# A change to a kernel

A Trainium2 kernel in Tile. Each change is traced through the code before it is run; then its result is given, and at the end why.

## The reference

~~~python
import numpy as np
import jax
import jax.numpy as jnp
def _softmax(x, axis=-1):
    return jax.nn.softmax(x, axis=axis)
def _gelu(x):
    return jax.nn.gelu(x, approximate=True)
def _silu(x):
    return jax.nn.silu(x)
def _sigmoid(x):
    return jax.nn.sigmoid(x)
def _layernorm(x, axis=-1, eps=1e-05):
    m = jnp.mean(x, axis=axis, keepdims=True)
    v = jnp.var(x, axis=axis, keepdims=True)
    return (x - m) / jnp.sqrt(v + eps)
def _scatter_add(tgt, idx, src, axis=0):
    return tgt.at[idx].add(src)
def _segment_sum(src, seg, n):
    return jax.ops.segment_sum(src, seg, n)
kernel_name = 'mk_gnn_preln_d1_gnn_r8_4bba0d'
def setup_inputs(seed: int=0):
    np.random.seed(seed)
    _w = jnp.asarray
    def _rec_inputs():
        import jax
        import jax.numpy as jnp
        _gk = jax.random.key(seed)
        x = -0.000202 + 1 * jax.random.normal(jax.random.fold_in(_gk, 1), (12500, 128), jnp.float32)
        src = jax.random.randint(jax.random.fold_in(_gk, 2), (400000,), 0, 12500, jnp.int32)
        dst = jnp.minimum((12500 * jax.random.uniform(jax.random.fold_in(_gk, 3), (400000,)) ** 2.0).astype(jnp.int32), 99999)
        _o = jnp.argsort(dst, stable=True)
        src = src[_o]
        dst = dst[_o]
        edge_attr_20 = jax.random.uniform(jax.random.fold_in(_gk, 12), (400000, 20), jnp.float32, 0.0, 1)
        edge_weight = jax.random.uniform(jax.random.fold_in(_gk, 13), (400000,), jnp.float32, 0.0, 0.999998)
        return (x, src, dst, edge_attr_20, edge_weight)
    x, src, dst, edge_attr_20, edge_weight = _rec_inputs()
    def _L0_gnn_setup():
        import jax, jax.numpy as jnp
        import numpy as np
        from jax.scipy.special import erf
        N_NODES = 6250
        N_EDGES = 100000
        N_BASIS = 128
        N_RBF = 20
        N_FILT = 128
        def smu(x, alpha=0.01, mu=2.5):
            return ((1 + alpha) * x + (1 - alpha) * x * erf(mu * (1 - alpha) * x)) / 2
        key = jax.random.key(seed)
        ks = jax.random.split(key, 16)
        x = jax.random.normal(ks[0], (N_NODES, N_BASIS), dtype=jnp.float32)
        f_ij = jax.random.uniform(ks[1], (N_EDGES, N_RBF), dtype=jnp.float32)
        rcut_ij = jax.random.uniform(ks[2], (N_EDGES,), dtype=jnp.float32)
        idx_i = jnp.sort(jax.random.randint(ks[3], (N_EDGES,), 0, N_NODES))
        idx_j = jax.random.randint(ks[4], (N_EDGES,), 0, N_NODES)
        s = lambda n: 1.0 / np.sqrt(n)
        W_in2f = jax.random.normal(ks[5], (N_FILT, N_BASIS), dtype=jnp.float32) * s(N_BASIS)
        W_f1 = jax.random.normal(ks[6], (N_FILT, N_RBF), dtype=jnp.float32) * s(N_RBF)
        b_f1 = jnp.zeros((N_FILT,), jnp.float32)
        W_f2 = jax.random.normal(ks[7], (N_FILT, N_FILT), dtype=jnp.float32) * s(N_FILT)
        b_f2 = jnp.zeros((N_FILT,), jnp.float32)
        W_o1 = jax.random.normal(ks[8], (N_BASIS, N_FILT), dtype=jnp.float32) * s(N_FILT)
        b_o1 = jnp.zeros((N_BASIS,), jnp.float32)
        W_o2 = jax.random.normal(ks[9], (N_BASIS, N_BASIS), dtype=jnp.float32) * s(N_BASIS)
        b_o2 = jnp.zeros((N_BASIS,), jnp.float32)
        return dict(x=x, f_ij=f_ij, rcut_ij=rcut_ij, idx_i=idx_i, idx_j=idx_j, W_in2f=W_in2f, W_f1=W_f1, b_f1=b_f1, W_f2=W_f2, b_f2=b_f2, W_o1=W_o1, b_o1=b_o1, W_o2=W_o2, b_o2=b_o2)
    _L0_gnn_all = _L0_gnn_setup()
    _L0_gnn_in = {k: v for k, v in _L0_gnn_all.items() if k in ('W_in2f', 'W_f1', 'b_f1', 'W_f2', 'b_f2', 'W_o1', 'b_o1', 'W_o2', 'b_o2')}
    del _L0_gnn_all
    return {'x': x, 'src': src, 'dst': dst, 'edge_attr_20': edge_attr_20, 'edge_weight': edge_weight, 'L0_gnn_W_in2f': _L0_gnn_in['W_in2f'], 'L0_gnn_W_f1': _L0_gnn_in['W_f1'], 'L0_gnn_b_f1': _L0_gnn_in['b_f1'], 'L0_gnn_W_f2': _L0_gnn_in['W_f2'], 'L0_gnn_b_f2': _L0_gnn_in['b_f2'], 'L0_gnn_W_o1': _L0_gnn_in['W_o1'], 'L0_gnn_b_o1': _L0_gnn_in['b_o1'], 'L0_gnn_W_o2': _L0_gnn_in['W_o2'], 'L0_gnn_b_o2': _L0_gnn_in['b_o2']}
def reference(x, src, dst, edge_attr_20, edge_weight, L0_gnn_W_in2f, L0_gnn_W_f1, L0_gnn_b_f1, L0_gnn_W_f2, L0_gnn_b_f2, L0_gnn_W_o1, L0_gnn_b_o1, L0_gnn_W_o2, L0_gnn_b_o2):
    import jax
    import jax.numpy as jnp
    def _L0_gnn_ref(x, f_ij, rcut_ij, idx_i, idx_j, W_in2f, W_f1, b_f1, W_f2, b_f2, W_o1, b_o1, W_o2, b_o2):
        import jax, jax.numpy as jnp
        import numpy as np
        from jax.scipy.special import erf
        N_NODES = 6250
        N_EDGES = 100000
        N_BASIS = 128
        N_RBF = 20
        N_FILT = 128
        def smu(x, alpha=0.01, mu=2.5):
            return ((1 + alpha) * x + (1 - alpha) * x * erf(mu * (1 - alpha) * x)) / 2
        h = x @ W_in2f.T
        Wij = smu(f_ij @ W_f1.T + b_f1) @ W_f2.T + b_f2
        Wij = Wij * rcut_ij[:, None]
        x_ij = h[idx_j] * Wij
        agg = jax.ops.segment_sum(x_ij, idx_i, num_segments=h.shape[0])
        out = smu(agg @ W_o1.T + b_o1) @ W_o2.T + b_o2
        return out
    h = jnp.maximum(_layernorm(x, axis=-1), 0.0)
    x = x + _L0_gnn_ref(h, edge_attr_20, edge_weight, src, dst, L0_gnn_W_in2f, L0_gnn_W_f1, L0_gnn_b_f1, L0_gnn_W_f2, L0_gnn_b_f2, L0_gnn_W_o1, L0_gnn_b_o1, L0_gnn_W_o2, L0_gnn_b_o2)
    return x
_drawn_inputs = setup_inputs
def setup_inputs(seed=0):
    import zlib
    import numpy as np
    out = dict(_drawn_inputs(seed))
    spreads = {'L0_gnn_b_f1': (0.0, 0.1),
     'L0_gnn_b_f2': (0.0, 0.1),
     'L0_gnn_b_o1': (0.0, 0.1),
     'L0_gnn_b_o2': (0.0, 0.1)}
    factors = {}
    for name, (base, spread) in spreads.items():
        noise = np.random.default_rng([zlib.crc32(name.encode()), seed]).standard_normal(out[name].shape)
        drawn = base * np.exp(spread * noise) if base else spread * noise
        out[name] = jnp.asarray(drawn.astype(out[name].dtype))
    for name, factor in factors.items():
        out[name] = (out[name] * factor).astype(out[name].dtype)
    return out
~~~

## The kernel

This version passes the check below. Parts that the changes do not touch are left out, as marked.

~~~python
import math
from contextlib import ExitStack
import concourse.bass as bass
import concourse.tile as tile
from concourse import mybir
from concourse._compat import with_exitstack
from concourse.masks import make_identity
F32 = mybir.dt.float32
BF = mybir.dt.bfloat16
I32 = mybir.dt.int32
F16 = mybir.dt.float16
U8 = mybir.dt.uint8
# ... lines 13 to 16 left out
PSUM = bass.MemoryType.PSUM
P = 128
EPS = 1e-5
ALPHA, MU = 0.01, 2.5
ZS = MU * (1.0 - ALPHA) * math.sqrt(2.0)
GC = (1.0 - ALPHA) / ZS
LIN = ALPHA / GC
SUP = 8
# ... lines 25 to 35 stand in the diff
SIGMA = 4.6
ROW = P + 1
BIG = 2047.0
ZP = 128
ROUND = 12582912.0
NOBIN_ROW = float(1 << 17)
# ... lines 42 to 61 left out
):
    nc = tc.nc
    N, D = x.shape
    R, E = f_t.shape
    NT = E // P
# ... lines 67 to 73 left out
    sups = chunks(NT, SUP)
    NS = len(sups)
    PER = SUP // GRP
    NG = (NT + GRP - 1) // GRP
# ... lines 78 to 85 left out
    EPOCHS = len(eps_of)
    CAP, ZMIN = [], []
    for a, n in eps_of:
        last_groups = UNPAIRED / (SUP // GRP)
        paired = n - last_groups if 0 < len(CAP) < len(eps_of) - 1 else 0
        if not CAP:
            paired = max(0, n - last_groups - FIRST_PAIRED / (SUP // GRP))
        late_one = len(CAP) >= len(eps_of) - SENT_LAST
        every = LATE_OF[1] / LATE_OF[0] if late_one else EVERY[len(CAP)]
        if late_one and paired:
            paired = n - LATE_FREE / (SUP // GRP)
        mean = (n + WIDER * paired / every) * SUP * P * P / N
        dev = SIGMA * math.sqrt((n + 2 * WIDER * paired / every) * SUP * P * P / N)
        CAP.append(math.ceil((mean + dev) / P) * P)
        ZMIN.append(max(0, math.floor((n * SUP * P * P / N - dev) / ZP) * ZP) if len(ZMIN) < BUFS else 0)
# ... lines 101 to 104 left out
    assert all(NB * c + P + max(CAP) + 2 * int(BIG) < NOBIN_ROW and c < BIG - 1 for c in CAP)
    const = ctx.enter_context(tc.tile_pool(name="const", bufs=1))
    dram = ctx.enter_context(tc.tile_pool(name="dram", bufs=1, space=bass.MemoryType.DRAM))
    HEAD = 4
    h_dram = dram.tile([N + P, 3 * D], BF, name="h_dram")
# ... lines 110 to 116 stand in the diff
    tab = dram.tile([N + P, D], F32, name="tab")
    NEWS = 20
    BATCH = 6
    STACK = 6 * R
    w_parts = dram.tile([2 * (STACK + 3), P], BF, name="w_parts")
    f_parts = dram.tile([STACK * (NS - NEWS), SUP * P], BF, name="f_parts")
# ... lines 123 to 132 left out
    def rows_in_thirds():
        nc.vector.tensor_scalar(prow, pcol, float(WIN), -float(WIN), op0=ALU.is_ge, op1=ALU.mult)
        nc.vector.tensor_add(prow, prow, pcol)
        nc.vector.tensor_scalar(late, pcol, float(2 * WIN), -float(WIN), op0=ALU.is_ge, op1=ALU.mult)
        nc.vector.tensor_add(prow, prow, late)
        nc.vector.tensor_scalar(nrow, prow, -1.0, None, op0=ALU.mult)
# ... lines 139 to 148 left out
    def early_constants():
# ... lines 150 to 152 left out
        nc.vector.tensor_scalar(lift, ident, BIG, None, op0=ALU.mult)
        nc.vector.scalar_tensor_tensor(tri, irow, pcol, lift, op0=ALU.is_gt, op1=ALU.add)
        nc.vector.tensor_scalar(pneg, pcol, -1.0, None, op0=ALU.mult)
        nc.vector.memset(bad, 0.0)
# ... lines 157 to 159 left out
    bad = const.tile([P, 5 + 2 * EPOCHS], F32, name="bad")
    lh = const.tile([P, 2, NC], F32, name="lh")
    EARLY = eps_of[-SENT_LAST][0]
    kept_tile = EARLY * SUP
    ix_kept = const.tile([P, NT - kept_tile], I32, name="ix_kept")
    kept_rows = dram.tile([P, NT - kept_tile, ROW], F32, name="kept_rows")
    assert NB <= 256
    hi_w, lo_w = [const.tile([P, -(-NT // 4) * 4], U8, name=name) for name in ("hi_b", "lo_b")]
    hi_b, lo_b = hi_w[:, 0:NT], lo_w[:, 0:NT]
# ... lines 169 to 177 left out
    mark = const.tile([P, GRP], F32, name="mark")
# ... lines 179 to 184 left out
    shift = const.tile([P, 1], F32, name="shift")
# ... lines 186 to 217 left out
    def rows_of_h(b, n, xn, xt, left, hs, psum):
# ... lines 219 to 222 left out
        def normed():
            for j in range(n):
                nc.scalar.activation(xn[:, j], x_sb[:, b + j, :], AF.Identity, scale=rstd[:, b + j:b + j + 1],
                                     bias=down[:, b + j:b + j + 1])
# ... lines 227 to 239 left out
        def first_copy():
            nc.scalar.activation(hs[:, :n, 0, :], kept[0][:, :n], AF.Copy)
        def first_rest():
            nc.vector.tensor_sub(left[:, :n], kept[0][:, :n], hs[:, :n, 0, :])
        def second_copy():
            nc.scalar.activation(hs[:, :n, 1, :], left[:, :n], AF.Copy)
# ... lines 246 to 251 left out
        def written():
            for to in (h_dram, h_head)[:1 + (b < HEAD)]:
                nc.sync.dma_start(to[b * P:(b + n) * P, :].rearrange("(b p) d -> p b d", p=P),
                                  hs[:, :n].rearrange("p n k d -> p n (k d)"))
        kept = [None]
# ... lines 257 to 274 left out
    def half(unit, po, ge):
        w = width(unit)
        nc.tensor.matmul(po[:, :w], w_o1, agg[:, unit[0] * P:unit[0] * P + w], start=True, stop=True)
        nc.scalar.activation(ge[:, :w], po[:, :w], AF.Gelu, scale=ZS / LIN, bias=bz)
    def bent(unit, po, ge, sm):
        w = width(unit)
        nc.vector.tensor_add(sm[:, :w], po[:, :w], ge[:, :w])
# ... lines 282 to 285 left out
    def stored(unit, py, xr, ys, queue):
        b, n, rows = unit
        nc.vector.tensor_add(ys[:rows, :n], py[:rows, :n], xr[:rows, :n, :])
        if rows == P:
            queue.dma_start(bin_rows(out, b, n), ys[:, :n])
        else:
            queue.dma_start(out[b * P:N, :], ys[:rows, 0])
# ... lines 293 to 299 stand in the diff
        marks = ps1.tile([P, GRP * P], F32, name="irow_ps")
        irow_ps = marks[:, 0:P]
        bins_ps = marks[:, (GRP - 1) * P:(GRP - 1) * P + NB // 2]
        mark_at = (0, P, 2 * P, P)
        NF = 3
        fbufs = [ld.tile([P, SUP * P], F32, name=f"f{i}", bufs=1) for i in range(NF)]
        def fill(i, engine):
            engine.memset(fbufs[i], 1.0)
        FEW = 10 * SUP
        def parts_tile():
            return edge.tile([P, GRP, 3, D], BF, name="hs")
# ... lines 311 to 313 left out
        def bank(name):
            banks.append(banks.pop(0))
            return ps1.tile([P, GRP, P], F32, name=banks[-1])
        def whole_bins(to, sf, si):
            nc.vector.tensor_copy(sf, si)
            rounded(to, sf, si.bitcast(F32))
        def rounded(to, sf, between):
            nc.vector.tensor_scalar(between, sf, 1.0 / P, -(P - 1) / (2.0 * P), op0=ALU.mult, op1=ALU.add)
            nc.vector.tensor_scalar(between, between, ROUND, None, op0=ALU.add)
            nc.vector.tensor_scalar(to, between, -ROUND, None, op0=ALU.add)
        def head_of(c, bank=bank):
            a, n = c * CH, min(CH, NT - c * CH)
            s0, m = a // GRP, (n + GRP - 1) // GRP
            rw = rowp.tile([P, ROWS, ROW], F32, name="rw").rearrange("p q r -> p (q r)")
# ... lines 328 to 332 left out
            kept = [None]
# ... lines 334 to 346 left out
            def spread():
                pb = kept[0] = bank("pb")
# ... lines 349 to 405 left out
        nc.scalar.activation(irow_ps, irow, AF.Copy)
# ... lines 407 to 409 left out
        nc.gpsimd.dma_start(h_dram[NB * P:N + P, :], zero[:N + P - NB * P, 0:3 * D // 2].bitcast(BF))
# ... lines 411 to 429 left out
        groups = [(t0 + a, g) for t0, nt in sups for a, g in chunks(nt, GRP)]
        flow, rest_of = [], list(range(EARLY, NS))
        start, gap = eps_of[1][0], (eps_of[5][0] - eps_of[1][0]) // (NS - EARLY)
        for s in range(EARLY):
            flow.append(s)
            if s >= start and (s - start) % gap == gap - 1 and rest_of:
                flow.append(rest_of.pop(0))
        flow += rest_of
        place_of = {s: i for i, s in enumerate(flow)}
        seq = [s * PER + i for s in flow for i in range(PER) if s * PER + i < NG]
        def at(p):
            return seq[p] if p < len(seq) else NG
# ... lines 442 to 446 left out
        paired, host, wanting, since_pair = {}, {}, [], 0
        ends_of = [(a + n) * PER - 1 for a, n in eps_of]
        for p, g in enumerate(seq):
            if g // PER >= EARLY:
                continue
# ... lines 452 to 458 stand in the diff
            elif wanting and p >= wanting[0][0] + 5:
                host[g] = wanting.pop(0)[1]
                assert k == epoch[host[g] // PER]
        assert not wanting
        LATE_END = eps_of[-1][0] * PER - 1
        late_pairs = [g for g in range(EARLY * PER + 2, LATE_END - 3) if (g - EARLY * PER) % LATE_OF[1] >= LATE_OF[1] - LATE_OF[0]]
        pair_no = {g: i for i, g in enumerate(list(paired) + late_pairs)}
# ... lines 466 to 471 left out
        assert len(late_pairs) * GRP <= NB
        late_keys = mv.rearrange("p b s -> p (b s)")[:, NB:NB + len(late_pairs) * GRP].rearrange("p (g j) -> p g j", j=GRP)
        so_end = const.tile([P, NB], F16, name="so_end")
        def load(s):
            if s >= NS:
                return
            t0, nt = sups[s]
            e0, n = t0 * P, nt * P
            if place_of[s] >= NEWS:
                i = place_of[s] - NEWS
                whole = fbufs[(NEWS + i // 2) % NF].bitcast(BF)
                if i % 2 == 0 and i < 2 * NF:
                    nc.vector.memset(whole[96:P, :], 1.0)
                fb = whole[:, i % 2 * SUP * P:(i % 2 + 1) * SUP * P]
# ... lines 486 to 496 left out
        def targets(s):
            t0, nt = sups[s]
            e0, n = t0 * P, nt * P
            rb = ld.tile([P, SUP * P], U8, name="rbc", bufs=3)
            nc.sync.dma_start(rb[:, :n], rel_dram[:, e0:e0 + n].to_broadcast([P, n]))
            loaded[s] += (rb,)
            if s < FEW // SUP:
# ... lines 504 to 506 left out
        def window(s):
            hw = ld.tile([P, PER, D], BF, name="hw")
# ... lines 509 to 515 left out
        def pick_part(g):
# ... lines 517 to 520 left out
                onehot[s] = edge.tile([P, SUP * P], BF, name="oh", bufs=3)
            o, n = i * GRP * P, groups[g][1] * P
            oh = onehot[s][:, o:o + n]
# ... lines 524 to 539 left out
        def double(s, engine):
# ... lines 541 to 543 left out
            to = doubled[s] = cnt.tile([P, SUP, 2], F16, name="ed")
# ... lines 545 to 562 left out
            return cnt.tile([P, GRP * P], F32, name="hic", bufs=2)
        def places_of_counts(g, n):
            kept = s_of(g) >= EARLY
# ... lines 566 to 617 left out
        def count(g):
# ... lines 619 to 641 left out
            if g + 1 == BY:
# ... lines 643 to 646 left out
                nc.vector.tensor_scalar(bad[:, 3:4], mm[:, 0:1], float(ZMIN[0]), None, op0=ALU.is_gt)
            if (g + 1 in first or g + 1 == NG) and g != LATE_END:
                limits_of(epoch[g // PER], after)
        def limits_of(k, after):
# ... lines 651 to 656 left out
                nc.vector.tensor_scalar(bad[:, i:i + 1], mm[:, 0:1], float(CAP[k]), None, op0=ALU.is_gt)
                nc.vector.tensor_scalar(bad[:, i + 1:i + 2], mm[:, 1:2], float(ZMIN[k]), None, op0=ALU.is_lt)
        def read(g):
            if g >= NG:
                return
            n = groups[g][1] + (g in host)
            pc, sl = counts.pop(g)
            nc.vector.tensor_reduce(sl[:, :n], pc[:, :n], op=ALU.max, axis=AX.X)
            slots[g] = sl
        def number(g):
# ... lines 667 to 669 left out
            t0, hic = begins[k]
            if s_of(g) < EARLY:
                ix = cnt.tile([P, GRP + 1], I32, name="ix", bufs=12)
            else:
                ix = ix_kept[:, t - kept_tile:t - kept_tile + n]
            sl = slots.pop(g)
            taken[g] = ix
            if g in pair_no:
                key = cnt.tile([P, GRP], F32, name="key") if g in paired else late_keys[:, late_pairs.index(g)]
                nc.vector.scalar_tensor_tensor(key, sl[:, :n], BIG + CAP[k] - 2, hic[:, t - t0:t - t0 + n],
                                               op0=ALU.min, op1=ALU.add)
                keys_of[g] = key
                if g not in paired:
                    nc.scalar.activation(ix[:, :2], key[:, :2], AF.Copy)
                return
            nc.vector.scalar_tensor_tensor(ix[:, :n], sl[:, :n], BIG + CAP[k] - 1, hic[:, t - t0:t - t0 + n],
                                           op0=ALU.min, op1=ALU.add)
# ... lines 687 to 693 stand in the diff
                nc.tensor.transpose(kt[:, j * P:(j + 1) * P], keys_of[g][:, j:j + 1].to_broadcast([P, P]), ident)
            matched[g] = kt
        def match(g):
            kt, key = matched[g], keys_of.pop(g)
            pp = edge.tile([P, 6 * P], F32, name="mt", bufs=2)
            for i in range(2):
                nc.vector.scalar_tensor_tensor(pp[:, i * 2 * P:(i + 1) * 2 * P].rearrange("p (j e) -> p j e", j=2),
                                               kt[:, :2 * P].rearrange("p (j e) -> p j e", j=2), key[:, 2 + i:3 + i],
                                               onesb.unsqueeze(1).to_broadcast([P, 2, P]),
                                               op0=ALU.is_equal, op1=ALU.mult, accum_out=met_of(g, i))
            matched[g] = (kt, pp)
        def rank_left(g):
            kt = matched[g][0]
# ... lines 707 to 709 left out
        def place_left(g):
            kt, pp = matched[g]
            at_ = cnt.tile([P, 2], F32, name="at")
            nc.vector.tensor_tensor(at_, spot, kt[:, 2 * P:2 * P + 2], op=ALU.subtract)
            nc.vector.tensor_tensor(pp[:, 4 * P:].rearrange("p (j e) -> p j e", j=2),
                                    irow_ps.unsqueeze(1).to_broadcast([P, 2, P]),
                                    at_.unsqueeze(2).to_broadcast([P, 2, P]), op=ALU.is_equal)
        left_at = {}
        def number_left(g):
# ... lines 719 to 731 stand in the diff
        def late_left(g):
            i = late_pairs.index(g) % LATE_LEFTS
            if len(late_lefts) <= i // 3:
                late_lefts.append(edge.tile([P, GRP * P], F32, name="ge"))
            o = i % 3 * (ROW + 1)
            return late_lefts[i // 3][:, o:o + ROW + 1]
        LATE_LEFTS = 6
        def take_pairs(g):
            po, ms, k = matched.pop(g), mixed[g], epoch[s_of(g)]
            lt = cnt.tile([P, ROW + 1], F32, name="lt", bufs=6) if g in paired else late_left(g)
# ... lines 742 to 748 stand in the diff
        def new(g):
            return place_of[s_of(g)] >= NEWS
        def by_edge(g):
            return new(g) and s_of(g) < EARLY
        def hide(g):
# ... lines 754 to 758 left out
            pu_names.append(pu_names.pop(0))
            nc.tensor.matmul(pu[:, :n], w1s if new(g) else w_f1, loaded[g // PER][0][:, o:o + n], start=True, stop=True)
            units_of[g] = pu
        def bend(g):
# ... lines 763 to 765 left out
            ge = edge.tile([P, GRP * P], F32, name="ge")
            nc.scalar.activation(ge[:, :n], units_of[g][:, :n], AF.Gelu, scale=ZS)
            hidden[g] = ge
        def smooth(g):
            if g >= NG:
                return
            if new(g):
                units_of.pop(g)
                return
            n = groups[g][1] * P
            sm = edge.tile([P, GRP * P], F32, name="sm", bufs=3)
            nc.vector.scalar_tensor_tensor(sm[:, :n], units_of.pop(g)[:, :n], LIN, hidden[g][:, :n],
                                           op0=ALU.mult, op1=ALU.add)
            hidden[g] = sm
        rows_of = {}
        def gather(g):
# ... lines 782 to 785 left out
            oh, hw = onehot[g // PER], loaded[g // PER][2]
            ph = ps1.tile([P, GRP * P], F32, name="ph")
            if by_edge(g):
                for j in range(groups[g][1]):
                    a = o + j * P
                    nc.tensor.matmul(ph[:, j * P:(j + 1) * P], oh[:3 * WIN, a:a + P], hw[:3 * WIN, g % PER, :],
# ... lines 792 to 794 left out
            if g // PER < FEW // SUP:
                for q in range(3):
                    nc.tensor.matmul(ph[:, :n], hw[:, q * D:(q + 1) * D], oh[:, o:o + n], start=(q == 0), stop=(q == 2))
            else:
                nc.tensor.matmul(ph[:, :n], hw[:3 * WIN, g % PER, :], oh[:3 * WIN, o:o + n], start=True, stop=True)
            rows_of[g] = ph
        def take(g):
# ... lines 802 to 804 left out
            hg = edge.tile([P, GRP * P], F32, name="hg")
            if by_edge(g):
                t = groups[g][0]
                for j in range(groups[g][1]):
                    nc.scalar.activation(hg[:, j * P:(j + 1) * P], rows_of[g][:, j * P:(j + 1) * P], AF.Copy,
                                         scale=w_sb[:, t + j:t + j + 1])
                rows_of[g] = hg
                return
            nc.scalar.activation(hg[:, :n], rows_of[g][:, :n], AF.Copy)
            rows_of[g] = hg
        pws = {}
        def weigh(g):
# ... lines 817 to 819 left out
            pw = ps1.tile([P, GRP * P], F32, name="pw")
            pws[g] = pw
            if not new(g):
                nc.tensor.matmul(pw[:, :n], w_f2, hidden.pop(g)[:, :n], start=True, stop=True)
                return
            ge, fb, o = hidden.pop(g), loaded[g // PER][0], g % PER * GRP * P
            if not by_edge(g):
                nc.tensor.matmul(pw[:, :n], w_f2, ge[:, :n], start=True, stop=False)
                nc.tensor.matmul(pw[:, :n], wls, fb[:, o:o + n], start=False, stop=True)
                return
            for a in range(0, n, P):
                nc.tensor.matmul(pw[:, a:a + P], ge[:, a:a + P], w_f2, start=(a == 0), stop=False, skip_group_check=True)
            for a in range(0, n, P):
# ... lines 833 to 863 stand in the diff
                mixed[g] = ms
                return
            mt = edge.tile([P, 6 * P], F32, name="mt", bufs=2)[:, :GRP * P]
            if new(g):
                nc.vector.tensor_tensor(mt[:, :n], pws.pop(g)[:, :n], rows_of.pop(g)[:, :n], op=ALU.mult)
                mixed[g] = mt
                return
            nc.vector.scalar_tensor_tensor(mt[:, :n], pws.pop(g)[:, :n], b2, rows_of.pop(g)[:, :n],
                                           op0=ALU.add, op1=ALU.mult)
            mixed[g] = mt
        def turn(g):
# ... lines 875 to 878 left out
            mt = mixed.pop(g)
            for j in range(n):
                if s_of(g) < EARLY:
                    nc.tensor.transpose(pt[:, j, :], mt[:, j * P:(j + 1) * P], ident)
                else:
                    nc.tensor.matmul(pt[:, j, :], mt[:, j * P:(j + 1) * P], w_o1, start=True, stop=True)
            mixed[g] = pt
        def send(g):
            if by_edge(g):
# ... lines 888 to 894 stand in the diff
                nc.scalar.activation(ms[:, j, 0:P], pt[:, j], AF.Copy, scale=w_sb[:, t + j:t + j + 1])
            if s_of(g) >= EARLY:
                nc.scalar.dma_start(kept_rows[:, t - kept_tile:t - kept_tile + n, :], ms[:, :n, :])
                return
            scatter(g, ms)
        def places_in(g, ms):
            t, n = groups[g]
            m = epoch[s_of(g)] // BUFS
            if m:
                nc.scalar.activation(ms[:, :n, P], lo_b[:, t:t + n], AF.Identity, bias=mark[:, m:m + 1])
            else:
                nc.scalar.activation(ms[:, :n, P], lo_b[:, t:t + n], AF.Copy)
        def scatter(g, ms):
# ... lines 908 to 919 stand in the diff
                k = epoch[g // PER]
                i = nc.gpsimd.indirect_dma_start(
                    out=(wide if g in host or g in pair_no else bufs)[k][:, :],
                    out_offset=bass.IndirectOffsetOnAxis(ap=ix, axis=0), in_=rows, in_offset=None)
                apart(i, f"slots{k}", f"slots{k}")
                if g < BY:
                    apart(i, "cleared", "filled")
# ... lines 927 to 934 left out
        def behind(k, c, n):
            i = order_of[k].index(c) + n
            return order_of[k][i] if i < len(order_of[k]) else None
        def fetch(k, c):
# ... lines 939 to 942 left out
            rw = rowp.tile([P, ROWS, ROW], F32, name="rw")
# ... lines 944 to 986 left out
        def fold():
            dst = plain.pop(0)
            w = dst.shape[1]
            po = ps1.tile([P, GRP * P], F32, name=("pu", "ph")[len(folded) % 2])
# ... lines 991 to 1022 left out
        LEFT = 24
        def few_places():
            nc.vector.scalar_tensor_tensor(lo_b[:, 0:FEW], hi_b[:, 0:FEW], -float(P), ssf, op0=ALU.mult, op1=ALU.add)
        def other_starts():
            m = tiles_of(0)
            nc.vector.tensor_scalar(begins[0][1][:, FEW:m], hi_b[:, FEW:m], float(CAP[0]), -BIG, op0=ALU.mult, op1=ALU.add)
# ... lines 1029 to 1038 left out
        def single_bank(name):
            return ps1.tile([P, GRP, P], F32, name=name)
        onehot[0] = edge.tile([P, SUP * P], BF, name="oh", bufs=3)
        loaded[0] = (fbufs[0], None, h_first.rearrange("p b k d -> p (b k d)"))
        pu, pw, ph, pt = [ps1.tile([P, GRP * P], F32, name=name) for name in ("pu", "pw", "ph", "pt")]
# ... lines 1044 to 1050 stand in the diff
            0, 1, *[rw[:, j * GRP:(j + 1) * GRP, 0:P] for j in range(3)], h_first,
            lambda name: {"pt": pt, "ph": ph}[name].rearrange("p (j e) -> p j e", j=GRP))
        spin = bank("pb")
        def idle(n):
            for _ in range(n):
# ... lines 1056 to 1060 left out
        def smooth_cut(o, w):
            nc.vector.scalar_tensor_tensor(sm[:, o:o + w], pu[:, o:o + w], LIN, ge[:, o:o + w], op0=ALU.mult, op1=ALU.add)
# ... lines 1063 to 1065 left out
        def take_cut(o, w):
            nc.scalar.activation(hg[:, o:o + w], ph[:, o:o + w], AF.Copy)
        def weigh_cut(o, w):
            nc.tensor.matmul(pw[:, o:o + w], w_f2, sm[:, o:o + w], start=True, stop=True)
        def mix_cut(o, w):
            nc.vector.scalar_tensor_tensor(mt[:, o:o + w], pw[:, o:o + w], b2, hg[:, o:o + w], op0=ALU.add, op1=ALU.mult)
        def turn_tile(j):
            nc.tensor.transpose(pt[:, j * P:(j + 1) * P], mt[:, j * P:(j + 1) * P], ident)
        def send_tile(j, ix):
            nc.scalar.activation(ms[:, j, 0:P], pt[:, j * P:(j + 1) * P], AF.Copy, scale=w_sb[:, j:j + 1])
            scatter_tile(0, ms, ix, j)
# ... lines 1077 to 1079 left out
        stats(edge, 0)
        nc.scalar.activation(rstd[:, 0:1], mv[:, 0:1, 1], AF.Sqrt, bias=eps)
# ... lines 1082 to 1085 left out
        for b in range(1, HEAD):
            stats(edge, b)
        nc.tensor.transpose(pw[:FEW, 0:P], dsf, ident)
        spread_tiles(0, pb0, 0, 1)
        turned()
        nc.scalar.activation(few, pw[:FEW, 0:P], AF.Copy)
# ... lines 1092 to 1096 left out
        nc.scalar.activation(rstd[:, 1:HEAD], mv[:, 1:HEAD, 1], AF.Sqrt, bias=eps)
# ... lines 1098 to 1109 left out
        nc.scalar.activation(w_f2, w_f2, AF.Copy, scale=GC)
# ... lines 1111 to 1345 left out
        HALF = SUP * P // 2
        def splitting(s0, c, h, early_one):
# ... lines 1348 to 1372 left out
            def kept_away():
                to = f_parts[(s0 - NEWS) * STACK:(s0 - NEWS + c) * STACK, h * HALF:(h + 1) * HALF]
                to = to.rearrange("(r x) e -> r x e", x=6)
# ... lines 1376 to 1482 left out
        assert not todo and by_edge(seq[-1])
        pu_names[:] = ["pu"]
        wanted = units
        def homes():
# ... lines 1487 to 1497 left out
            for name in ("hg", "sm", "hg", "sm", "sm"):
                yield edge.tile([P, GRP * P], F32, name=name, bufs=3 if name == "sm" else 2)
            yield zero[:, 0:GRP * P]
            yield edge.tile([P, 6 * P], F32, name="mt", bufs=2)[:, :GRP * P]
# ... lines 1502 to 1508 left out
        def biased(n):
            if 0 <= n < len(wanted):
                with_bias(*rows_got[n], nc.vector)
        back = {}
# ... lines 1513 to 1532 stand in the diff
            for a, b, at_ in ((0, n, met), (n, len(pair_no), more_met)):
                by_pair = at_[:, :2 * (b - a)].rearrange("p (g i) -> p g i", i=2)
                for i in range(2):
                    nc.tensor.matmul(few_met[:, a:b], ones_h, by_pair[:, :, i], start=(i == 0), stop=(i == 1))
# ... lines 1537 to 1543 stand in the diff
            nc.vector.tensor_scalar(bad[:, 0:1], ends[:, 0:1], 0.0, None, op0=ALU.is_lt)
            nc.vector.tensor_scalar(bad[:, 1:2], ends[:, 1:2], float(WIN - 1), None, op0=ALU.is_gt)
            bs = const.tile([P, 1], F32, name="bs")
            nc.vector.tensor_reduce(bs, bad, op=ALU.add, axis=AX.X)
            pn = ps1.tile([P, GRP * P], F32, name="pc")[:, 0:1]
# ... lines 1549 to 1552 left out
        since, of_left, ranks = [so_end], {}, {}
        def count_left(g):
            i = late_pairs.index(g)
            so = rings[1][:, i % 8]
            rows_of_bins(epoch[s_of(g)])
            nc.vector.scalar_tensor_tensor(so, bin_row, left_of[g][1], since[0], op0=ALU.is_equal, op1=ALU.add)
# ... lines 1559 to 1563 left out
        def place_of_left(g):
            k = epoch[s_of(g)]
            pc, sl = of_left.pop(g)
            nc.vector.tensor_reduce(sl[:, 0:1], pc[:, 0], op=ALU.max, axis=AX.X)
            ix = ranks[g] = cnt.tile([P, GRP + 1], I32, name="ix", bufs=12)
            nc.vector.scalar_tensor_tensor(ix[:, 0:1], sl[:, 0:1], BIG + CAP[k] - 1, left_of[g][1],
                                           op0=ALU.min, op1=ALU.add)
        g1 = EARLY * PER
# ... lines 1572 to 1576 left out
        for g in range(g1, NG):
            k = chores(g)
            refill(g + AHEAD_OF)
            if g + 2 in late_pairs:
                spread_keys(g + 2)
                match(g + 2)
            if g + 1 in late_pairs:
                permute(g + 1)
# ... lines 1585 to 1591 stand in the diff
                place_left(g + 2)
            if g - 1 in late_pairs:
                place_of_left(g - 1)
            if g in late_pairs:
                number_left(g)
# ... lines 1597 to 1613 left out
                latest[name] = rowp.tile(shape, F32, name=name, **({"bufs": 2} if name == "se" else {}))
            return latest[name][:, i % 3 * GRP:i % 3 * GRP + units[i][1]]
        def fetch_unit(i):
            if i < len(units):
                b, n, _ = units[i]
                rw = thirds["rw"][i] = third("rw", i, [P, ROWS, ROW])
# ... lines 1620 to 1628 left out
        def summed_up(i):
            n, rw, se = units[i][1], thirds["rw"].pop(i), thirds["se"].pop(i)
# ... lines 1631 to 1635 left out
        def bend_unit(i):
            w = width(units[i])
            ge = edge.tile([P, GRP * P], F32, name="ge")
            nc.scalar.activation(ge[:, :w], part_of(units[i]), AF.Gelu, scale=ZS / LIN, bias=bz)
            sm = bent_of[i] = edge.tile([P, SUP * P], BF, name="oh", bufs=3).bitcast(F32)
            engine = nc.gpsimd if units[i][1] == GRP else nc.vector
            engine.tensor_add(sm[:, :w], part_of(units[i]), ge[:, :w])
        def rest_unit(i):
            if 0 <= i < len(units):
                out_of[i] = ps1.tile([P, GRP, P], F32, name=("pu", "ph", "pw", "pt")[i % 4])
                rest(units[i], bent_of.pop(i), out_of[i])
        def store_unit(i):
            if not 0 <= i < len(units):
# ... lines 1649 to 1655 stand in the diff
                nc.gpsimd.tensor_add(ys, ys, xr)
                nc.sync.dma_start(bin_rows(out, b, n), ys)
            else:
                stored(unit, py, xr, ys, nc.sync)
        for i in range(4 * 3):
# ... lines 1661 to 1679 left out
    with tc.If(flag > 0):
        with tc.tile_pool(name="gl", bufs=1) as gl, tc.tile_pool(name="gps", bufs=1, space=PSUM) as gps:
# ... lines 1682 to 1688 left out
            nc.vector.tensor_scalar(drop, pcol, float(N), None, op0=ALU.add)
            before = gl.tile([P, P], F32, name="before")
            nc.vector.tensor_scalar(before, irow, pcol, None, op0=ALU.is_lt)
            fb = gl.tile([R + 1, P], F32, name="gfb")
            nc.vector.memset(fb, 1.0)
            with tc.For_i(0, NT, 1) as t:
# ... lines 1695 to 1701 left out
                h3 = gl.tile([P, 3 * D], BF, name="gh3")
# ... lines 1703 to 1705 left out
                hg = gl.tile([P, D], F32, name="ghg")
# ... lines 1707 to 1726 left out
                pw = gps.tile([P, P], F32, name="gpw")
                nc.tensor.matmul(pw, onesb[0:1], b2row, start=True, stop=False)
                nc.tensor.matmul(pw, sm, w_f2, start=False, stop=True)
                ms = gl.tile([P, P], F32, name="gms")
# ... lines 1731 to 1738 left out
                ix = gl.tile([P, 1], I32, name="gix")
# ... lines 1740 to 1752 left out
        with tc.tile_pool(name="gfin", bufs=1) as fin, tc.tile_pool(name="gfps", bufs=1, space=PSUM) as fps:
            for unit in units:
                xr, ys = fin.tile([P, GRP, P], F32, name="xr"), fin.tile([P, GRP, P], F32, name="ys")
                ge, sm = fin.tile([P, GRP * P], F32, name="fge"), fin.tile([P, GRP * P], F32, name="fsm")
                po, py = fps.tile([P, GRP * P], F32, name="gpo"), fps.tile([P, GRP, P], F32, name="gpy")
# ... lines 1758 to 1800 left out
~~~

## The check

Each version is built for the chip and then run in the instruction-level simulator with its race detector on. The run must end, and the outputs must be finite and agree with the reference within bounds. A version can fail by a data race, a semaphore race, a deadlock, NaN or inf, wrong values, a read of memory that it has not written, or a refusal by the build. The simulator fills memory that was never written with NaN and refuses most reads of bytes that still belong to an earlier tile. Tile gives a tile its slot at its first write; tiles of one tag take their slots in the order in which the code first writes them, while other ready work may be reordered; a deadlock over slots is found when the kernel is built.

## Change 1, to the kernel above

~~~diff
--- before.py
+++ after.py
@@ -25,11 +25,12 @@
 GRP = 4
 WIN = 42
 PARTS = (59, 58, 58, 58, 47, 37, 27, 24, 16, 7)
-EVERY = (3,) + (2.5,) * 7
+EVERY = (3,) * 5 + (2.5,) * 3
 UNPAIRED = 10
 FIRST_PAIRED = 50
-LATE_OF = 2, 3
+LATE_OF = 1, 3
 LATE_FREE = 6
+LEFT = 112
 WIDER = 0.17
 SENT_LAST = 2
 BUFS = 3
@@ -110,7 +111,7 @@
     h_head = dram.tile([HEAD * P, 3 * D], BF, name="h_head")
     rel_dram = dram.tile([1, E], U8, name="rel_dram")
     SPILL = P + int(BIG) + max(CAP)
-    SPILLS = 4
+    SPILLS = 3
     stores = [dram.tile([NB * CAP[k] + SPILLS * SPILL, ROW], F32, name=f"buf{k}") for k in range(min(BUFS, EPOCHS))]
     bufs = [stores[k % BUFS][0:NB * CAP[k], :] for k in range(EPOCHS)]
     wide = [stores[k % BUFS][0:NB * CAP[k] + SPILLS * SPILL, :] for k in range(EPOCHS)]
@@ -293,7 +294,7 @@
     with tc.tile_pool(name="ld", bufs=4) as ld, \
             tc.tile_pool(name="edge", bufs=2) as edge, \
             tc.tile_pool(name="cnt", bufs=3) as cnt, \
-            tc.tile_pool(name="msg", bufs=8) as msg, \
+            tc.tile_pool(name="msg", bufs=9) as msg, \
             tc.tile_pool(name="row", bufs=4) as rowp, \
             tc.tile_pool(name="ps1", bufs=1, space=PSUM) as ps1, \
             tc.manual_schedule(engines={ET.PE, ET.DVE, ET.Activation, ET.SP}):
@@ -452,7 +453,7 @@
             since_pair += 1
             k = epoch[g // PER]
             if (since_pair >= (math.floor, math.ceil)[len(paired) % 2](EVERY[k]) and (k or p >= FIRST_PAIRED)
-                    and seq[p - 1] // PER < EARLY and g + UNPAIRED < ends_of[k]):
+                    and max(seq[p - 2:p]) // PER < EARLY and g + UNPAIRED < ends_of[k]):
                 paired[g] = len(paired)
                 wanting.append((p, g))
                 since_pair = 0
@@ -687,7 +688,7 @@
             if g in host:
                 nc.vector.scalar_tensor_tensor(ix[:, GRP:], sl[:, GRP:], BIG + CAP[k] - 1, left_of[host[g]][1],
                                                op0=ALU.min, op1=ALU.add)
-        keys_of, left_of, matched, apart_of = {}, {}, {}, {}
+        keys_of, left_of, matched = {}, {}, {}
         def spread_keys(g):
             kt = ps1.tile([P, GRP * P], F32, name="pt" if g in paired else "pw")
             for j in range(2):
@@ -719,13 +720,13 @@
             (po, at_), i = left_at.pop(g), SPILLS * epoch[s_of(g)] + pair_no[g] % SPILLS
             nc.vector.tensor_scalar(at_, po, NOBIN_ROW, drow[:, i:i + 1], op0=ALU.add, op1=ALU.min)
         def permute(g):
-            pp, cd = matched.pop(g)[1], apart_of.pop(g)
+            pp, ms = matched.pop(g)[1], mixed[g]
             po = ps1.tile([P, GRP * P], F32, name="pt")
             for j in range(3):
                 w = ROW + 1 if j == 2 else ROW
                 for i in range(2):
                     o = (4 + i if j == 2 else 2 * i + j) * P
-                    nc.tensor.matmul(po[:, j * (ROW + 1):j * (ROW + 1) + w], pp[:, o:o + P], cd[:, i, :w],
+                    nc.tensor.matmul(po[:, j * (ROW + 1):j * (ROW + 1) + w], pp[:, o:o + P], ms[:, i, ROW:ROW + w],
                                      start=(i == 0), stop=(i == 1))
             matched[g] = po
         late_lefts = []
@@ -742,7 +743,7 @@
             at_ = cnt.tile([P, 1], F32, name="lat")
             o = 2 * (ROW + 1)
             left_at[g] = (lt[:, ROW:], at_)
-            nc.scalar.activation(ms[:, 1::2, :], po[:, :o].rearrange("p (j r) -> p j r", j=2)[:, :, 0:ROW], AF.Copy)
+            nc.scalar.activation(ms[:, :, ROW:2 * ROW], po[:, :o].rearrange("p (j r) -> p j r", j=2)[:, :, 0:ROW], AF.Copy)
             nc.scalar.activation(lt, po[:, o:o + ROW + 1], AF.Copy)
             left_of[g] = (lt[:, :ROW], at_)
         units_of = {}
@@ -833,31 +834,37 @@
                 nc.tensor.matmul(pw[:, a:a + P], fb[:, o + a:o + a + P], wls, start=False, stop=(a + P == n),
                                  skip_group_check=True)
         mixed = {}
+        def message_tile():
+            return msg.tile([P, 2 * (2 * ROW + 1)], F32, name="ms")
+        def as_rows(ms):
+            return ms[:, :GRP * ROW].rearrange("p (j r) -> p j r", r=ROW)
+        def as_pairs(ms):
+            return ms.rearrange("p (u r) -> p u r", u=2)
+        def by_tile(pairs):
+            return pairs[:, :, 0:2 * ROW].rearrange("p u (a r) -> p a u r", a=2)
         def mix(g):
             if g >= NG:
                 return
             n = groups[g][1] * P
             if by_edge(g):
                 t, n = groups[g]
-                ms = msg.tile([P, GRP, ROW], F32, name="ms")
+                ms = message_tile()
                 pw, hg = pws.pop(g), rows_of.pop(g)
                 if g in paired:
                     k = epoch[s_of(g)]
                     m, t0, hic = k // BUFS, *begins[k]
-                    cd = msg.tile([P, 2, ROW + 1], F32, name="cd", bufs=2)
-                    pw, hg = [v.rearrange("p (j f) -> p j f", f=P) for v in (pw, hg)]
+                    ms = mixed[g] = as_pairs(ms)
+                    pw, hg = [v.rearrange("p (a u f) -> p a u f", a=2, f=P) for v in (pw, hg)]
                     nc.scalar.activation(taken[g][:, :2], keys_of[g][:, :2], AF.Copy)
-                    nc.vector.tensor_tensor(cd[:, :, 0:P], pw[:, 2:], hg[:, 2:], op=ALU.mult)
-                    nc.vector.tensor_tensor(ms[:, 0::2, 0:P], pw[:, :2], hg[:, :2], op=ALU.mult)
-                    for to, a in ((cd, t + 2), (ms[:, 0::2], t)):
-                        if m:
-                            nc.scalar.activation(to[:, :, P], lo_b[:, a:a + 2], AF.Identity, bias=mark[:, m:m + 1])
-                        else:
-                            nc.scalar.activation(to[:, :, P], lo_b[:, a:a + 2], AF.Copy)
-                    nc.scalar.activation(cd[:, :, P + 1], hic[:, t + 2 - t0:t + 4 - t0], AF.Identity, bias=shift)
-                    apart_of[g] = cd
-                    mixed[g] = ms
+                    nc.vector.tensor_tensor(by_tile(ms)[:, :, :, 0:P], pw, hg, op=ALU.mult)
+                    place = lo_b[:, t:t + GRP].rearrange("p (a u) -> p a u", a=2)
+                    if m:
+                        nc.scalar.activation(by_tile(ms)[:, :, :, P], place, AF.Identity, bias=mark[:, m:m + 1])
+                    else:
+                        nc.scalar.activation(by_tile(ms)[:, :, :, P], place, AF.Copy)
+                    nc.scalar.activation(ms[:, :, 2 * ROW], hic[:, t + 2 - t0:t + 4 - t0], AF.Identity, bias=shift)
                     return
+                ms = as_rows(ms)
                 nc.vector.tensor_tensor(ms[:, :n, 0:P], pw.rearrange("p (j f) -> p j f", f=P)[:, :n],
                                         hg.rearrange("p (j f) -> p j f", f=P)[:, :n], op=ALU.mult)
                 places_in(g, ms)
@@ -888,7 +895,7 @@
                 scatter(g, mixed.pop(g))
                 return
             t, n = groups[g]
-            ms = msg.tile([P, GRP, ROW], F32, name="ms")
+            ms = as_rows(message_tile())
             places_in(g, ms)
             pt = mixed.pop(g)
             for j in range(n):
@@ -908,12 +915,12 @@
             ix = taken.pop(g)
             if g in pair_no:
                 for j in range(2):
-                    scatter_rows(g, ms[:, 2 * j:2 * j + 2].rearrange("p j r -> p (j r)"), ix[:, j:j + 1])
+                    scatter_rows(g, ms[:, j, 0:2 * ROW], ix[:, j:j + 1])
                 return
             for j in range(groups[g][1]):
                 scatter_tile(g, ms, ix, j)
             if g in host:
-                scatter_rows(g, left_of.pop(host[g])[0], ix[:, GRP:])
+                scatter_rows(g, left_of.pop(host[g])[0][:LEFT], ix[:LEFT, GRP:])
         def scatter_tile(g, ms, ix, j):
                 scatter_rows(g, ms[:, j, :], ix[:, j:j + 1])
         def scatter_rows(g, rows, ix):
@@ -1044,7 +1051,7 @@
         ge, hg = [edge.tile([P, GRP * P], F32, name=name) for name in ("ge", "hg")]
         sm = edge.tile([P, GRP * P], F32, name="sm", bufs=3)
         mt = edge.tile([P, 6 * P], F32, name="mt", bufs=2)[:, :GRP * P]
-        ms = msg.tile([P, GRP, ROW], F32, name="ms")
+        ms = as_rows(message_tile())
         few = edge.tile([FEW, P], U8, name="few", bufs=1)
         rw = rowp.tile([P, ROWS, ROW], F32, name="rw")
         normed, turned, shorn, product, first_part, other_parts, first_copy, first_rest, *_ = rows_of_h(
@@ -1513,20 +1520,16 @@
         def refill(g):
             if g < NG:
                 t, n = groups[g]
-                back[g] = msg.tile([P, GRP, ROW], F32, name="ms")
+                ms, kept = message_tile(), kept_rows[:, t - kept_tile:t - kept_tile + n, :]
                 if g in pair_no:
                     t0, hic = begins[epoch[s_of(g)]]
-                    if late_pairs.index(g) % 5 < 3:
-                        cd = edge.tile([P, SUP * P], BF, name="oh", bufs=3).bitcast(F32)[:, :2 * (ROW + 1)]
-                        cd = apart_of[g] = cd.rearrange("p (j r) -> p j r", j=2)
-                    else:
-                        cd = apart_of[g] = msg.tile([P, 2, ROW + 1], F32, name="cd", bufs=2)
-                    nc.sync.dma_start(back[g][:, 0::2, :], kept_rows[:, t - kept_tile:t - kept_tile + 2, :])
-                    nc.sync.dma_start(cd[:, :, 0:ROW], kept_rows[:, t - kept_tile + 2:t - kept_tile + 4, :])
-                    nc.scalar.activation(cd[:, :, P + 1], hic[:, t + 2 - t0:t + 4 - t0], AF.Identity, bias=shift)
-                    mixed[g] = back[g]
+                    ms = back[g] = mixed[g] = as_pairs(ms)
+                    for a in range(2):
+                        nc.sync.dma_start(ms[:, :, a * ROW:(a + 1) * ROW], kept[:, 2 * a:2 * a + 2, :])
+                    nc.scalar.activation(ms[:, :, 2 * ROW], hic[:, t + 2 - t0:t + 4 - t0], AF.Identity, bias=shift)
                     return
-                nc.sync.dma_start(back[g][:, :n, :], kept_rows[:, t - kept_tile:t - kept_tile + n, :])
+                back[g] = as_rows(ms)
+                nc.sync.dma_start(back[g][:, :n, :], kept)
         def flag_formed():
             few_met = ps1.tile([P, GRP * P], F32, name="pc")[:, :len(pair_no)]
             n = min(len(pair_no), 3 * D // 2)
@@ -1537,7 +1540,7 @@
             least_met = const.tile([P, 1], F32, name="least_met")
             nc.vector.tensor_reduce(least_met, few_met, op=ALU.min, axis=AX.X)
             i = 4 + 2 * EPOCHS
-            nc.vector.tensor_scalar(bad[:, i:i + 1], least_met, float(P), None, op0=ALU.is_lt)
+            nc.vector.tensor_scalar(bad[:, i:i + 1], least_met, float(2 * P - LEFT), None, op0=ALU.is_lt)
             ends = const.tile([P, 2], F32, name="ends")
             nc.vector.tensor_reduce(ends[:, 0:1], lh[:, 0], op=ALU.min, axis=AX.X)
             nc.vector.tensor_reduce(ends[:, 1:2], lh[:, 1], op=ALU.max, axis=AX.X)
@@ -1585,7 +1588,7 @@
                 take_pairs(g + 1)
             scatter(g, back.pop(g))
             if g - 3 in late_pairs:
-                scatter_rows(g - 3, left_of.pop(g - 3)[0], ranks.pop(g - 3)[:, 0:1])
+                scatter_rows(g - 3, left_of.pop(g - 3)[0][:LEFT], ranks.pop(g - 3)[:LEFT, 0:1])
             parts(lo + (hi - lo) // 2)
             if g + 2 in late_pairs:
                 rank_left(g + 2)
@@ -1649,7 +1652,7 @@
                 return
             py, (was, xr), unit = out_of.pop(i), rows_got.pop(0), units[i]
             assert was == unit
-            ys = msg.tile([P, GRP, ROW], F32, name="ms")[:, :, 0:P]
+            ys = as_rows(message_tile())[:, :, 0:P]
             if i % 3 == 1 and i < len(units) - 8:
                 b, n, rows = unit
                 nc.scalar.activation(ys, py, AF.Copy)
~~~

### Trace

1. The hunks in order:
   - Constants: `EVERY` becomes 3 for five epochs, `LATE_OF` becomes 1, 3, and a module-level `LEFT = 112` is new.
   - `SPILLS` goes 4 to 3 (DRAM stores, `drow` columns).
   - `msg` bufs go 8 to 9.
   - The pairing condition looks two places back in `seq`.
   - `apart_of` is gone, and `permute` reads the pair's second half from `mixed[g]`.
   - `take_pairs` writes columns `ROW:2*ROW` of the same tile.
   - `message_tile`, `as_rows`, `as_pairs` and `by_tile` are new, and `mix`, `send`, the head, `refill` and `store_unit` use them.
   - `scatter` sends `ms[:, j, 0:2*ROW]`. Leftover rows and their indices are cut with `[:LEFT]`, in `scatter` and in the late loop.
   - `flag_formed` compares with `2 * P - LEFT`.

2. Layout of the message tile. It has 2*(2*129+1) = 518 floats. `as_rows` takes 516 of them as 4 x 129. `as_pairs` gives u=2 blocks of 259. `by_tile` takes 258 of each block and splits them into a=2 by 129, so tile a*2+u lands at u*259 + a*129. `pw` is split `(a u f)`, the same numbering. For t+2 and t+3 (a=1) the data stands at column 129 of blocks 0 and 1. `ms[:, :, 2 * ROW]` is column 258, the bin key of tiles 2 and 3, inside the block. The multiply has three free dims, one PSUM input and one SBUF input. That is legal.

3. Does `permute` read only written bytes? For j=2, w = 130, so it reads `ms[:, i, 129:259]`: message 129..256, place 257, key 258. All three are written in `mix`. In the late path two DMAs of 129 columns each fill 0..257, and the activation fills 258. Nothing is left unwritten.

4. Does `take_pairs` overwrite the half that `permute` still needs? It reads `po`, which needs every `permute` matmul finished, and then writes `ms[:, :, ROW:2*ROW]`. The data dependency through PSUM orders it. The scatter of block j sends 258 contiguous floats: the row of tile j, then its matched partner. `ix[:, j:j+1]` is the key of tile j. Closed.

5. Space. Before: 8 x 2064 + 2 x 1040 = 18592 bytes. After: 9 x 2072 = 18648, with some padding. Before padding the growth is small, so no sum is formed.

6. Spill rows. The index is `SPILLS * epoch + pair_no[g] % SPILLS`, and the store holds `SPILLS * SPILL` extra rows. Both use the same name. `drow` itself is in lines left out.

7. Which value does `LEFT` have at `[:LEFT]`? The diff puts `LEFT = 112` at module level. The kernel text also has `LEFT = 24` at eight spaces, just before `def few_places()`, inside the `with tc.tile_pool(...)` body of the kernel function. No hunk touches that line. An assignment anywhere in a function body makes the name local to that function unless it is declared `global` or `nonlocal` there, so `scatter`, `flag_formed` and the late loop all resolve `LEFT` to the kernel's own cell, not to the module's 112.

8. When is the cell read? Closures read it at the call. First-epoch pairs need `p >= FIRST_PAIRED`, that is 50, and a host comes at least five later. Those scatters are issued by the main flow after `LEFT = 24` has run. So the value is 24, and the build sees no unbound name.

9. What does 24 do to the rows? A pair holds 256 rows on each side, spread over about 12500/128 = 98 bins, or 2.6 per bin and side. The expected shared count per bin is about 2.6 - 0.9 = 1.7, so about 165 rows meet and about 90 are left. The name 112 fits this: 256 - 112 = 144 matches suffice. With 24, only the first 24 of about 90 leftover rows are sent, in `left_of.pop(host[g])[0][:LEFT]`, with `ix[:LEFT, GRP:]`. Some 66 messages per pair never reach a slot.

10. Are their slots skipped or reused? `number` computes `ix[:, GRP:]` from `sl[:, GRP:]` for all 128 partitions, and the host reads `groups[g][1] + (g in host)` count tiles. Leftovers therefore take slots, and later rows go beyond them. The 66 slots stay holes inside their bins.

11. What stands in a hole? `ZMIN[0]` from the printed formula: n=59 gives a mean of 59*8*128*128/12500 = 619. Less the deviation of about 120 this is near 500, floored to 384. The check `mm < ZMIN` treats the first ZMIN slots of each bin as surely filled, which points to clearing only above them. The clearing lines are left out. At group 50 about 50*512/98 = 261 slots per bin are taken, so pairs from 50 to about 73 make holes below 384. In the first epoch no other scatter writes those rows of `buf0`.

12. Who reads them? `fetch` loads slot rows with their place column, and the sums go through matmul. The simulator fills never-written DRAM with NaN. A NaN message times a zero selector is NaN, so one that reached the bin sums would poison them. If the holes had been cleared instead, the rows would simply be missing.

13. Does the guard rescue it? `least_met < 2*128 - 24 = 232` is true at about 165, so `bad` is set and the `tc.If(flag > 0)` path should recompute everything. That comes after the fast path has consumed the holes, so NaN on the way precedes it. Whether a run would survive to the fallback and pass rests on left-out lines.

14. Remaining places. `LATE_OF` 1 of 3 keeps late pairs three groups apart, so the six `late_left` slots cover them. The late loop cuts `ranks` with the same 24, dropping rows there too. `store_unit` takes `as_rows(...)[:, :, 0:P]`, the same shape as before.

15. Weighing. The layout change holds. The certain fault is the shadowed `LEFT`: 24 rows are sent where about 90 are needed, leaving unwritten slots that the summing reads. The forecast is NaN met in the sums. A never-written read reported as such is the near alternative, and a rescue by the fallback the less likely one.

Verdict before the run: it produces NaN or inf (chance of passing: 14 in 100).

### Result

The version produced NaN or inf.

~~~text
NonfiniteError: buf0_63 has 1161 nan elements, 0.5859375%
~~~

## Trying a fix

Steps 7 to 11 found it. The 1161 NaN elements of `buf0_63` are 9 rows of `ROW` = 129, unwritten holes from leftovers cut at 24 rather than 112. A repair must give the cut its own name and leave the inner `LEFT = 24` to its likely left-out users.

~~~diff
--- before.py
+++ after.py
@@ -31,5 +31,5 @@
 LATE_OF = 1, 3
 LATE_FREE = 6
-LEFT = 112
+LEFT_SENT = 112
 WIDER = 0.17
 SENT_LAST = 2
@@ -921,5 +921,5 @@
                 scatter_tile(g, ms, ix, j)
             if g in host:
-                scatter_rows(g, left_of.pop(host[g])[0][:LEFT], ix[:LEFT, GRP:])
+                scatter_rows(g, left_of.pop(host[g])[0][:LEFT_SENT], ix[:LEFT_SENT, GRP:])
         def scatter_tile(g, ms, ix, j):
                 scatter_rows(g, ms[:, j, :], ix[:, j:j + 1])
@@ -1541,5 +1541,5 @@
             nc.vector.tensor_reduce(least_met, few_met, op=ALU.min, axis=AX.X)
             i = 4 + 2 * EPOCHS
-            nc.vector.tensor_scalar(bad[:, i:i + 1], least_met, float(2 * P - LEFT), None, op0=ALU.is_lt)
+            nc.vector.tensor_scalar(bad[:, i:i + 1], least_met, float(2 * P - LEFT_SENT), None, op0=ALU.is_lt)
             ends = const.tile([P, 2], F32, name="ends")
             nc.vector.tensor_reduce(ends[:, 0:1], lh[:, 0], op=ALU.min, axis=AX.X)
@@ -1589,5 +1589,5 @@
             scatter(g, back.pop(g))
             if g - 3 in late_pairs:
-                scatter_rows(g - 3, left_of.pop(g - 3)[0][:LEFT], ranks.pop(g - 3)[:LEFT, 0:1])
+                scatter_rows(g - 3, left_of.pop(g - 3)[0][:LEFT_SENT], ranks.pop(g - 3)[:LEFT_SENT, 0:1])
             parts(lo + (hi - lo) // 2)
             if g + 2 in late_pairs:
~~~

All three users of the cut now resolve to 112, so about 90 leftovers per pair fit, and the guard asks for 144 matches where about 165 are expected. No tile or space total changes. The remaining risks are a pair with more than 112 leftovers, which would leave holes again, and a fault in the late loop or in the three spill regions that the NaN hid. The layout steps hold, so passing is likelier than not. Chance of passing: 82 in 100.

The patched version passed the check.

The run confirms that the cut at 112 leaves no NaN and that the outputs agree; the patched version was not run on a chip. The patch cures the fault, giving up no overlap and no part of the change. The late-loop cut and the guard at 144 were not tested alone. That left-out lines use `LEFT = 24` was a guess, marked "likely". A new name for the inner constant and all its users would serve as well, so the "must" of the try is too strict. The pass does not show whether the outputs came from the fast path or from the `tc.If(flag > 0)` path.

## Why change 1 failed

The deciding rule is Python scoping, and it comes from the code: a name assigned anywhere in a function, and not declared `global` or `nonlocal` there, is local to it, and its nested helpers that do not assign the name themselves read that local, not the module's value. Before the change no printed helper read `LEFT` for a cut, and all 128 leftover rows were sent.

A chip would also leave the holes, with old bytes in them. The guard `least_met` below 232 would set `bad`, and the `tc.If(flag > 0)` path may recompute the result; those lines are largely left out, so the harm there is not settled.

The trace in hindsight. The forecast was right, and by the real cause. Step 7 decided it, and the figures of steps 9 to 11 recount correctly as estimates. Step 15 says "NaN met in the sums"; the message names `buf0_63`, the slot store itself, and not a sum. Steps 11 and 12 rested on left-out clearing and fetching lines; the result bears out that at least nine rows of `buf0` were neither written nor cleared. Step 13 left the rescue open: in the simulator the NaN stopped the run, on a chip it stays open. The late cut named in step 14 is repaired in the patched version as well.

To carry over. When a change adds a module-level constant that is read inside a long kernel function with nested helpers, search that function for another assignment of the same name, then recompute every slice and guard with the value that really binds.
